# A change to a kernel

A Trainium2 kernel in raw Bass for eight cores. Each change is traced through the code before it is run; then its result is given, and at the end why.

## The inputs

From the reference program:

~~~python
kernel_name = 'mk_decoder_preln_d4_seqx_r8_9e159d'
~~~

The reference program's inputs, by name, type and shape, before any split over the cores:

~~~text
x: float32 [8, 256, 128]
ctx_1024: float32 [8, 64, 128]
mask_1xSxS2_if1: int32 [1, 256, 64]
L0_attn_Wq: float32 [128, 128]
L0_attn_Wk: float32 [128, 128]
L0_attn_Wv: float32 [128, 128]
L0_attn_Wo: float32 [128, 128]
L0_attn_norm_w: float32 [16]
L0_xattn_Wq: float32 [128, 128]
L0_xattn_bq: float32 [128]
L0_xattn_Wk: float32 [128, 128]
L0_xattn_bk: float32 [128]
L0_xattn_Wv: float32 [128, 128]
L0_xattn_bv: float32 [128]
L0_xattn_Wo: float32 [128, 128]
L0_xattn_bo: float32 [128]
L0_ffn_weight: float32 [128, 128]
L0_ffn_bias: float32 [128]
L1_attn_W_kv: float32 [128, 32]
L1_attn_g_kv: float32 [32]
L1_attn_W_kdec: float32 [32, 128]
L1_attn_W_vdec: float32 [32, 128]
L1_attn_W_q: float32 [128, 64]
L1_attn_W_qdec: float32 [64, 128]
L1_attn_W_krope: float32 [128, 512]
L1_attn_W_qrope: float32 [64, 512]
L1_attn_W_o: float32 [128, 128]
L1_ffn_centroids: float32 [16, 128]
L1_ffn_expert_biases: float32 [16]
L1_ffn_Wr: float32 [16, 128, 128]
L1_ffn_br: float32 [16, 128]
L1_ffn_Ws: float32 [2, 128, 128]
L1_ffn_bs: float32 [2, 128]
L2_attn_q_proj_weight: float32 [128, 128]
L2_attn_k_proj_weight: float32 [128, 128]
L2_attn_v_proj_weight: float32 [128, 128]
L2_attn_o_proj_weight: float32 [128, 128]
L2_xattn_Wq: float32 [128, 128]
L2_xattn_bq: float32 [128]
L2_xattn_Wk: float32 [128, 128]
L2_xattn_bk: float32 [128]
L2_xattn_Wv: float32 [128, 128]
L2_xattn_bv: float32 [128]
L2_xattn_Wo: float32 [128, 128]
L2_xattn_bo: float32 [128]
L2_ffn_router_w: float32 [64, 128]
L2_ffn_e_bias: float32 [64]
L2_ffn_gate_w: float32 [64, 128, 64]
L2_ffn_up_w: float32 [64, 128, 64]
L2_ffn_down_w: float32 [64, 64, 128]
L2_ffn_sh_gate_w: float32 [128, 256]
L2_ffn_sh_up_w: float32 [128, 256]
L2_ffn_sh_down_w: float32 [256, 128]
L3_attn_wq: float32 [128, 128]
L3_attn_wk: float32 [128, 128]
L3_attn_wv: float32 [128, 128]
L3_attn_wo: float32 [128, 128]
L3_attn_norm1_w: float32 [128]
L3_attn_norm2_w: float32 [128]
L3_attn_w1: float32 [512, 128]
L3_attn_w2: float32 [128, 512]
L3_attn_w3: float32 [512, 128]
L3_xattn_Wq: float32 [128, 128]
L3_xattn_bq: float32 [128]
L3_xattn_Aq: float32 [16, 128]
L3_xattn_Bq: float32 [128, 16]
L3_xattn_Wf: float32 [256, 128]
L3_xattn_bf: float32 [256]
L3_xattn_Af: float32 [16, 128]
L3_xattn_Bf: float32 [256, 16]
L3_xattn_Wp: float32 [128, 128]
L3_xattn_bp: float32 [128]
L3_xattn_Ap: float32 [16, 128]
L3_xattn_Bp: float32 [128, 16]
L3_ffn_Wr: float32 [8, 128]
L3_ffn_W1: float32 [8, 512, 128]
L3_ffn_b1: float32 [8, 512]
L3_ffn_W2: float32 [8, 128, 512]
L3_ffn_b2: float32 [8, 128]
~~~

## The kernel

This version passes the check below. Parts that the changes do not touch are left out, as marked.

~~~python
from contextlib import ExitStack, contextmanager
import numpy as np
import concourse.bass as bass
from concourse import mybir
F32 = mybir.dt.float32
F32R = mybir.dt.float32r
BF16 = mybir.dt.bfloat16
I32 = mybir.dt.int32
ALU = mybir.AluOpType
ACT = mybir.ActivationFunctionType
X = mybir.AxisListType.X
ds = bass.ds
P = 128
ALL = 8
# ... lines 15 to 17 left out
ALL_TILES = ALL * T
# ... lines 19 to 125 left out
def linear_attention_and_cross(nc, net):
    H, D, G = 8, 16, 2
    J = H // G
    DUO, FIRST = 2, 4
# ... lines 130 to 132 left out
    CROSS, TT, PREPARE = ALL // DUO, DUO * T, ALL
# ... lines 134 to 137 left out
    with layer(nc, net, "l0a") as (sem, sb):
# ... lines 139 to 153 left out
        x_kT, x_vT, key_map = sb("x_kT", [P, ALL * C]), sb("x_vT", [P, ALL * C]), sb("key_map", [P, ALL * C])
        key_bias, masked_bias, row_keep = sb("key_bias", [P, ALL * C]), sb("masked_bias", [P, ALL, T, C]), sb("row_keep", [P, CROSS, TT, C])
        values = sb("values", [C, ALL, P])
# ... lines 157 to 174 left out
        kv_psum, kq_psum, kv_ready, kq_ready = sem("kv_psum"), sem("kq_psum"), sem("kv_ready"), sem("kq_ready")
# ... lines 176 to 180 left out
        V_READS, KQ_READS = 3, 3
# ... lines 182 to 187 left out
        kv_ps, w_ps = ps[:, 7, 0:3 * P], ps[:, 6, 0:3 * P]
        amax_ps = ps[:, 5, 0:P]
        ctx_ps, x_k_ps, x_v_ps, map_ps, bias_ps, values_ps = ps[:, 0, :], ps[:, 1, :], ps[:, 2, :], ps[:, 3, :], ps[:, 0, :], ps[0:C, 1:3, :]
        def x_hT_ps(c):
            return ps[:, 6 + c % 2, :]
        def x_s_ps(c):
            return ps[:, (0, 3)[c % 2], 0:TT * C]
        def x_pT_ps(c):
            return ps[0:C, 1 + c % 2, :]
        def x_y_ps(c):
            return ps[:, 4 + c % 2, :]
        with nc.Block(no_gpsimd_drain=True) as block:
            @block.gpsimd
            def _(pool):
                pool.memset(net.zeros_bf[:], 0.0).then_inc(zeroed, 1)
                pool.memset(v1[:], 0.0).then_inc(cleared, 1)
                pool.memset(state[:], 0.0).then_inc(cleared, 1)
                pool.wait_ge(cleared, 2)
                def counts(b):
                    pool.wait_ge(scaled, 1 if T * (b + 1) <= FIRST else 2)
                    if b > 1:
                        pool.wait_ge(o_psum, b - 1)
                    pool.tensor_copy(v1[:, b % 2, :, :, D:E1], net.rstd[:, b * T:(b + 1) * T].unsqueeze(2).unsqueeze(3).to_broadcast([P, T, H, 1])).then_inc(counted, 1)
                for b in range(2):
                    counts(b)
                for b in range(ALL):
                    duo = b // DUO
                    rows = slice(b % DUO * T * H, (b % DUO + 1) * T * H)
                    pool.wait_ge(raw_ready, b + 1)
                    if duo > 1:
                        pool.wait_ge(rms_step, rms_steps * (duo - 1))
                    pool.tensor_tensor(sq[:, duo % 2, rows], raw[:, duo % 2, rows], raw[:, duo % 2, rows], ALU.mult).then_inc(squared, 1)
                    if b + 2 < ALL:
                        counts(b + 2)
                    if b == 2:
                        make_constants(pool, net, made)
                    if b % DUO == DUO - 1:
                        pool.wait_ge(rms_step, rms_steps * (duo + 1))
                        pool.wait_ge(onT_psum, duo)
                        pool.tensor_tensor(on[:], raw[:, duo % 2, :, 0:D], rms[:].unsqueeze(2).to_broadcast([P, ROWS, D]), ALU.mult).then_inc(on_ready, 1)
                both = [m[:].unsqueeze(1).to_broadcast([P, DUO, T, C]) for m in (keep, penalty)]
                pool.wait_ge(mask_ready, 2)
                pool.wait_ge(map_ready, 2)
                for c in range(CROSS):
                    own = slice(DUO * c, DUO * (c + 1))
                    bias = key_bias[:, DUO * c * C:DUO * (c + 1) * C].rearrange("p (j c) -> p j c", j=DUO).unsqueeze(2).to_broadcast([P, DUO, T, C])
                    pool.tensor_tensor(masked_bias[:, own], bias, both[0], ALU.mult).then_inc(bias_step, 1)
                    pool.wait_ge(bias_step, c + 1)
                    pool.tensor_tensor(masked_bias[:, own], masked_bias[:, own], both[1], ALU.add).then_inc(masked_ready, 1)
                    pool.wait_ge(x_norm_step, norm_steps(EARLY) + (norm_steps(TT) if c == CROSS - 1 else 0))
                    scale = net.rstd[:, c * TT:(c + 1) * TT].rearrange("p (j t) -> p j t", j=DUO).unsqueeze(3).to_broadcast([P, DUO, T, C])
                    pool.tensor_tensor(row_keep[:, c].rearrange("p (j t) c -> p j t c", j=DUO), scale, both[0], ALU.mult).then_inc(keep_ready, 1)
                pool.wait_ge(ctx_ready, 1)
                for j in range(2):
                    pool.tensor_copy(net.ctxT2[:, :, j * C:(j + 1) * C], net.ctxT[:, 0:B * C].rearrange("p (b c) -> p b c", c=C)).then_inc(doubled, 1)
                for c in range(CROSS):
                    pool.wait_ge(x_tail_step, 3 * TT * (c + 1))
                    if c > 1:
                        pool.wait_ge(ends_ready, c - 1)
                    tiles = slice(c * TT, (c + 1) * TT)
                    pool.tensor_tensor(x_centred[:, c % 2], net.x[:, tiles, :], net.mean[:, tiles].unsqueeze(2).to_broadcast([P, TT, P]),
                                       ALU.subtract).then_inc(row_centred, 1)
                pool.wait_ge(doubled, 2)
            @block.tensor
            def _(pe):
                pe.wait_ge(zeroed, 1)
                keep_warm(pe, net, 14)
                pe.wait_ge(net.loaded["L0_attn"], 16)
                pe.wait_ge(centring_ready, 1)
                pe.matmul(w_ps[:, 0:2 * P], centring[:], w["Wkv"], start=True, stop=True)
                pe.matmul(w_ps[:, 2 * P:3 * P], centring[:], w["Wq"], start=True, stop=True).then_inc(w_psum, 1)
                w_k, w_kv, w_v, w_q = W[:, 0:P], W[:, 0:2 * P], W[:, P:2 * P], W[:, 2 * P:3 * P]
                def state_turn(b):
                    if b == 0:
                        pe.wait_ge(amax_ready, 1)
                        pe.transpose(amax_ps, amax[:].to_broadcast([P, P]), ident).then_inc(amax_psum, 1)
                    pe.wait_ge(counted, b + 1)
                    pe.wait_ge(kq_ready, KQ_READS * (b + 1))
                    pe.wait_ge(kv_ready, V_READS * (b + 1))
                    pe.matmul(state_ps.rearrange("p (h e) -> p h e", e=E1), k0[:, b % 2], v1[:, b % 2, 0, :, 0:E1],
                              start=True, stop=True).then_inc(state_psum, 1)
                def diagonal_turn(b):
                    pe.wait_ge(s_ready, T * b)
                    for t in range(T):
                        tokens = slice(t * P, (t + 1) * P)
                        for c in range(2):
                            for i in range(4):
# ... lines 275 to 280 stand in the diff
                    pe.wait_ge(oT_ready, b + 1)
                    pe.wait_ge(raw_ready, b)
                    if b > DUO:
                        pe.wait_ge(tail_step, tail_steps * ((b - 1) // DUO - 1) + 1)
                    for t in range(T):
                        for g in range(G):
                            last = pe.transpose(oTT_ps[:, (t * G + g) * P:(t * G + g + 1) * P],
                                                oT[:, g * S + t * P:g * S + (t + 1) * P], ident)
                    last.then_inc(oTT_psum, 1)
                def project_turn(b):
                    pe.wait_ge(w_ready, 1)
                    pe.wait_ge(net.loaded[f"xT{b * X_LOADS // ALL}"], 16)
                    pe.wait_ge(kv_ready, V_READS * b)
                    tokens = [slice((b * T + t) * P, (b * T + t + 1) * P) for t in range(T)]
                    both = slice(b * S, (b + 1) * S)
                    pe.matmul(kv_ps[:, 0:2 * P], net.xT[:, tokens[0]], w_kv, start=True, stop=True)
                    pe.matmul(kv_ps[:, 2 * P:3 * P], net.xT[:, tokens[1]], w_v, start=True, stop=True).then_inc(kv_psum, 1)
                    pe.wait_ge(state_ready, b)
                    pe.matmul(kq_ps[:, 0:S], w_k, net.xT[:, both], start=True, stop=True)
                    pe.matmul(kq_ps[:, S:2 * S], w_q, net.xT[:, both], start=True, stop=True).then_inc(kq_psum, 1)
                def output_turn(b):
                    def products(g, t):
                        for j in range(J):
                            last = pe.matmul(o_ps[32 * j:32 * j + 32, g * S + t * P:g * S + (t + 1) * P], v1[:, b % 2, t, g * J + j, :],
                                             sT[:, t, g * J + j, :], start=(t == 0), stop=(t == 0 or g == G - 1))
                        return last
                    pe.wait_ge(oT_ready, b)
                    pe.wait_ge(s_ready, T * b + 1)
                    for g in range(G):
                        products(g, 0)
                    pe.wait_ge(state_ready, b + 1)
                    for g in range(G):
                        pe.matmul(o_ps[:, g * S + P:(g + 1) * S], state[:, g * J:(g + 1) * J, :].rearrange("p j e -> p (j e)"), q[:, b % 2, P:S],
                                  start=(g == 0), stop=False)
                    pe.wait_ge(s_ready, T * b + 2)
                    for g in range(G):
                        last = products(g, 1)
                    last.then_inc(o_psum, 1)
                def columns_turn(b):
                    if b % DUO == DUO - 1:
                        duo = b // DUO
                        pe.wait_ge(on_ready, duo + 1)
                        pe.wait_ge(raw_ready, min(b + 2, ALL))
                        for t in range(DUO * T):
                            last = pe.transpose(onT_ps[:, t * P:(t + 1) * P], on[:, t * H:(t + 1) * H, :].rearrange("p h d -> p (h d)"), ident)
                        last.then_inc(onT_psum, 1)
                def final_turn(b):
                    if b % DUO == DUO - 1:
                        pe.wait_ge(wo_ready, 1)
                        pe.wait_ge(onT_ready, b // DUO + 1)
                        for t in range(DUO * T):
                            last = pe.matmul(y_ps[:, t * P:(t + 1) * P], onT[:, t * P:(t + 1) * P], Wo[:], start=True, stop=True)
                        last.then_inc(y_psum, 1)
                def context_turn(_):
                    pe.wait_ge(net.loaded["ctx"], 16)
                    pe.wait_ge(net.loaded["L0_xattn"], 16)
                    pe.wait_ge(s_ready, T * ALL)
                    for n in range(ALL * C // P):
                        last = pe.transpose(ctx_ps[:, n * P:(n + 1) * P], net.ctx[:, n, :], ident)
                    last.then_inc(ctx_psum, 1)
                    pe.wait_ge(ctx_ready, 1)
                    pe.matmul(x_k_ps, wx["Wk"], net.ctxT[:], start=True, stop=True).then_inc(x_kv_psum, 1)
                    pe.matmul(x_v_ps, wx["Wv"], net.ctxT[:], start=True, stop=True).then_inc(x_kv_psum, 1)
                def map_turn(_):
                    pe.wait_ge(x_k_ready, 1)
                    pe.wait_ge(q_centred, 3)
                    pe.matmul(map_ps, WqT[:], x_kT[:], start=True, stop=True).then_inc(map_psum, 1)
                    pe.matmul(bias_ps, wx["bq"].to_broadcast([P, P]), x_kT[:], start=True, stop=True).then_inc(map_psum, 1)
                def values_turn(_):
                    pe.wait_ge(x_v_ready, 1)
                    for b in range(ALL):
                        last = pe.matmul(values_ps[:, b // 4, (b % 4) * P:(b % 4 + 1) * P], x_vT[:, b * C:(b + 1) * C], wx["Wo"], start=True, stop=True)
                    last.then_inc(values_psum, 1)
                def x_input_turn(c):
                    pe.wait_ge(tail_step, tail_steps * c + 1)
                    if c > 1:
                        pe.wait_ge(x_hT_ready, c - 1)
                    if c == 0:
                        pe.wait_ge(state_ready, ALL)
                    if c == 1:
                        pe.wait_ge(kv_ready, V_READS * ALL)
                    for t in range(TT):
                        last = pe.transpose(x_hT_ps(c)[:, t * P:(t + 1) * P], net.x[:, c * TT + t, :], ident)
                    last.then_inc(x_hT_psum, 1)
                def x_score_turn(c):
                    if c == 0:
                        pe.wait_ge(map_ready, 2)
                    if c > 1:
                        pe.wait_ge(x_s_step, 2 * (c - 2) + 1)
                    keep_warm(pe, net, FILL if c else 0, (0, 3)[c % 2])
                    pe.wait_ge(x_hT_ready, c + 1)
                    for t in range(TT):
                        own = slice((DUO * c + t // T) * C, (DUO * c + t // T + 1) * C)
                        last = pe.matmul(x_s_ps(c)[:, t * C:(t + 1) * C], x_hT[:, c % 2, t * P:(t + 1) * P], key_map[:, own], start=True, stop=True)
                    last.then_inc(x_s_psum, 1)
                def x_probs_turn(c):
                    if c == 0:
                        pe.wait_ge(values_ready, 1)
                    if c > 1:
                        pe.wait_ge(x_pT_ready, c - 1)
                    keep_warm(pe, net, FILL, 1 + c % 2)
                    pe.wait_ge(x_p_ready, TT * (c + 1))
                    for t in range(TT):
                        last = pe.transpose(x_pT_ps(c)[:, t * P:(t + 1) * P], x_p[:, c % 2, t, :], ident)
                    last.then_inc(x_pT_psum, 1)
                def x_output_turn(c):
                    if c == 0:
                        pe.wait_ge(oT_ready, ALL)
                    if c == 1:
                        pe.wait_ge(tail_step, tail_steps * CROSS)
                    if c > 1:
                        pe.wait_ge(x_tail_step, 3 * TT * (c - 2) + TT)
                    keep_warm(pe, net, FILL, 4 + c % 2)
                    pe.wait_ge(x_pT_ready, c + 1)
                    for t in range(TT):
# ... lines 396 to 402 stand in the diff
            @block.scalar
            def _(act):
                def rows_turn(b):
                    duo = b // DUO
                    act.wait_ge(oTT_psum, b + 1)
                    if duo > 1:
                        act.wait_ge(on_ready, duo - 1)
                    act.copy(raw[:, duo % 2, b % DUO * T * H:(b % DUO + 1) * T * H],
                             oTT_ps.rearrange("p (h e) -> p h e", e=32)[:, :, 0:E1]).then_inc(raw_ready, 1)
                def project_turn(b):
                    def values():
                        act.wait_ge(kv_psum, b + 1)
                        act.wait_ge(scaled, 1 if T * (b + 1) <= FIRST else 2)
                        for t in range(T):
                            n = b * T + t
                            act.activation(v1[:, b % 2, t, :, 0:D], kv_ps[:, (t + 1) * P:(t + 2) * P].rearrange("p (h d) -> p h d", h=H), ACT.Copy,
                                           scale=rstd_squared[:, n:n + 1]).then_inc(kv_ready, 1)
                        act.copy(k0[:, b % 2], kv_ps[:, 0:P]).then_inc(kv_ready, 1)
                    if b > 0:
                        values()
                    act.wait_ge(kq_psum, b + 1)
                    for c in range(2):
                        act.activation(kz[:, b % 2, c, :], kq_ps[:, 0:S], ACT.Copy, scale=w["of_side"][:, c:c + 1]).then_inc(kq_ready, 1)
                    act.copy(q[:, b % 2], kq_ps[:, S:2 * S]).then_inc(kq_ready, 1)
                    if b == 0:
                        values()
                def output_turn(b):
                    act.wait_ge(o_psum, b + 1)
                    act.copy(oT[:], o_ps).then_inc(oT_ready, 1)
                def columns_turn(b):
                    if b % DUO == DUO - 1:
                        act.wait_ge(onT_psum, b // DUO + 1)
                        act.copy(onT[:], onT_ps).then_inc(onT_ready, 1)
                act.wait_ge(w_psum, 1)
                act.copy(W[:], w_ps).then_inc(w_ready, 1)
                act.wait_ge(net.loaded["L0_attn"], 16)
                act.activation(Wo[:], w["Wo"], ACT.Copy, scale=w["norm_w"]).then_inc(wo_ready, 1)
                act.wait_ge(cleared, 2)
                def context_turn(_):
                    act.wait_ge(ctx_psum, 1)
                    act.copy(net.ctxT[:], ctx_ps).then_inc(ctx_ready, 1)
                    act.wait_ge(net.loaded["L0_xattn"], 16)
                    act.wait_ge(x_kv_psum, 1)
                    act.activation(x_kT[:], x_k_ps, ACT.Identity, bias=wx["bk"]).then_inc(x_k_ready, 1)
                    act.wait_ge(x_kv_psum, 2)
                    act.activation(x_vT[:], x_v_ps, ACT.Identity, bias=wx["bv"]).then_inc(x_v_ready, 1)
                def map_turn(_):
                    act.wait_ge(map_psum, 1)
                    act.mul(key_map[:], map_ps, x_scale).then_inc(map_ready, 1)
                    act.wait_ge(map_psum, 2)
                    act.mul(key_bias[:], bias_ps, x_scale).then_inc(map_ready, 1)
                def x_input_turn(c):
                    act.wait_ge(x_hT_psum, c + 1)
                    if c > 1:
                        act.wait_ge(x_s_psum, c - 1)
                    act.copy(x_hT[:, c % 2], x_hT_ps(c)).then_inc(x_hT_ready, 1)
                def x_score_turn(c):
                    act.wait_ge(max_ready, c + 1)
                    if c > 1:
                        act.wait_ge(x_pT_psum, c - 1)
                        act.wait_ge(inverted, c - 1)
                    for t in range(TT):
                        act.activation(x_p[:, c % 2, t, :], x_s[:, c % 2, t, :], ACT.Exp, bias=nmax[:, c % 2, t:t + 1],
                                       accum_out=total[:, c % 2, t:t + 1]).then_inc(x_p_ready, 1)
                def x_probs_turn(c):
                    act.wait_ge(x_pT_psum, c + 1)
                    if c > 1:
                        act.wait_ge(x_y_psum, c - 1)
                    act.copy(x_pT[:, c % 2], x_pT_ps(c)).then_inc(x_pT_ready, 1)
                in_turns(act, [(-PREPARE - 3, x_probs_turn, CROSS),
                               (-1, rows_turn, ALL), (-PREPARE, context_turn, 1), (1, project_turn, ALL),
                               (-PREPARE - 1, map_turn, 1), (-PREPARE - 1, x_input_turn, CROSS),
                               (-2, columns_turn, ALL), (0, output_turn, ALL),
                               (-PREPARE - 2, x_score_turn, CROSS)])
            @block.vector
            def _(dve):
                dve.wait_ge(net.loaded["ident"], 16)
                dve.tensor_scalar(centring[:], ident, -1.0 / P, None, ALU.add).then_inc(centring_ready, 1)
                def scales(some, before):
                    norm_scales(dve, net, norm_step, some, before)
                    dve.wait_ge(norm_step, before + norm_steps(some.stop - some.start))
                    dve.tensor_scalar(floor[:, some], net.norm_a[:, some], LN_EPS, None, ALU.mult).then_inc(moments, 1)
                    dve.tensor_tensor(rstd_squared[:, some], net.rstd[:, some], net.rstd[:, some], ALU.mult).then_inc(scaled, 1)
                def statistics(first, last):
                    for n in range(first, last):
                        if n % (ALL_TILES // X_LOADS) == 0:
                            dve.wait_ge(net.loaded[f"x{n * X_LOADS // ALL_TILES}"], 16)
                        dve.bn_stats(net.stats[:, n, :], net.x[:, n, :]).then_inc(moments, 1)
                statistics(0, FIRST)
                dve.wait_ge(moments, FIRST)
                scales(slice(0, FIRST), 0)
                dve.wait_ge(net.loaded["L0_ffn"], 16)
                dve.tensor_reduce(amax[:], w8, X, ALU.max, apply_absolute_value=True).then_inc(amax_ready, 1)
                quantising = Steps(dve, quant_step, 0, SCALE_STEPS + 1 + QUANT_STEPS)
                dve.wait_ge(net.loaded["L0_attn"], 16)
                dve.wait_ge(cleared, 2)
                def scales_turn(b):
                    if b == 0:
                        statistics(FIRST, ALL_TILES)
                        dve.wait_ge(moments, ALL_TILES + 1)
                        scales(slice(FIRST, ALL_TILES), norm_steps(FIRST))
                        dve.wait_ge(moments, ALL_TILES + 2)
                def quantise_turn(b):
                    if b == 0:
                        dve.wait_ge(amax_psum, 1)
                        quantising.done(dve.tensor_reduce(amax_all[:], amax_ps, X, ALU.max))
                    elif b == 3:
                        quantising.settle()
                        fp8_scale(quantising, amax_all[:], w_scale[:], net.w_inverse[:])
                        quantising.done(dve.tensor_scalar(w_scaled[:], w8, w_scale[:], None, ALU.mult))
                        quantising.settle()
                        quantise(quantising, w_scaled[:], w_power[:], net.w_quantised[:])
                        quantising.close()
                def state_turn(b):
                    dve.wait_ge(state_psum, b + 1)
                    dve.wait_ge(o_psum, b)
                    dve.tensor_tensor(state[:, :, 0:E1], state_ps.rearrange("p (h e) -> p h e", e=E1),
                                      w["of_head16"].unsqueeze(2).to_broadcast([P, H, E1]), ALU.mult).then_inc(state_ready, 1)
                def diagonal_turn(b):
                    dve.wait_ge(s_psum, b + 1)
# ... lines 523 to 528 stand in the diff
                    duo = b // DUO
                    own = Steps(dve, rms_step, duo, rms_steps)
                    dve.wait_ge(squared, DUO * (duo + 1))
                    dve.wait_ge(on_ready, duo)
                    own.done(dve.tensor_reduce(var[:], sq[:, duo % 2, :, 0:D], X, ALU.add))
                    lowest = floor[:, duo * DUO * T:(duo + 1) * DUO * T].unsqueeze(2).to_broadcast([P, DUO * T, H])
                    own.done(dve.scalar_tensor_tensor(den[:].rearrange("p (n h) -> p n h", h=H), sq[:, duo % 2, :, D].rearrange("p (n h) -> p n h", h=H),
                                                      LN_EPS, lowest, ALU.mult, ALU.max))
                    own.settle()
                    own.done(dve.scalar_tensor_tensor(var[:], var[:], 1.0 / D, den[:], ALU.mult, ALU.add))
                    own.settle()
                    inverse_root(own, var[:], rms[:], tmp[:])
                    own.close()
                def final_turn(b):
                    if b % DUO == DUO - 1:
                        duo = b // DUO
                        own = Steps(dve, tail_step, duo, tail_steps)
                        dve.wait_ge(y_psum, duo + 1)
                        residual(own, net, duo, y_ps.rearrange("p (t d) -> p t d", d=P), DUO * T)
                        own.close()
                def x_scales(some, before):
                    norm_scales(dve, net, x_norm_step, some, before)
                def early_scales_turn(_):
                    dve.wait_ge(counted, ALL)
                    dve.wait_ge(tail_step, tail_steps * (CROSS - 1))
                    x_scales(slice(0, EARLY), 0)
                def mask_turn(_):
                    dve.wait_ge(net.loaded["mask"], 16)
                    dve.tensor_scalar(keep[:], net.mask[:], 0, None, ALU.not_equal).then_inc(mask_ready, 1)
                    dve.wait_ge(mask_ready, 1)
                    dve.tensor_scalar(penalty[:], keep[:], -1.0, 1.0e9, ALU.add, ALU.mult).then_inc(mask_ready, 1)
                def centre_turn(_):
                    dve.wait_ge(net.loaded["L0_xattn"], 16)
                    dve.bn_stats(q_mean[:, 0:6], wx["WqT"]).then_inc(q_centred, 1)
                    dve.wait_ge(q_centred, 1)
                    dve.bn_aggr(q_mean[:, 6:8], q_mean[:, 0:6]).then_inc(q_centred, 1)
                    dve.wait_ge(q_centred, 2)
                    dve.tensor_scalar(WqT[:], wx["WqT"], q_mean[:, 6:7], None, ALU.subtract).then_inc(q_centred, 1)
                def late_scales_turn(_):
                    dve.wait_ge(tail_step, tail_steps * CROSS)
                    x_scales(slice(EARLY, ALL_TILES), norm_steps(EARLY))
                def values_turn(_):
                    dve.wait_ge(values_psum, 1)
                    dve.tensor_tensor(values[:], values_ps.rearrange("c a (b d) -> c (a b) d", d=P),
                                      wx["bo"][0:C].unsqueeze(1).to_broadcast([C, ALL, P]), ALU.add).then_inc(values_ready, 1)
                def x_score_turn(c):
                    own = Steps(dve, x_s_step, c, 2)
                    by_row = x_s[:, c % 2].rearrange("p t c -> p (t c)")
                    dve.wait_ge(x_s_psum, c + 1)
                    dve.wait_ge(keep_ready, c + 1)
                    if c > 1:
                        dve.wait_ge(x_p_ready, TT * (c - 1))
                    own.done(dve.tensor_tensor(by_row, x_s_ps(c), row_keep[:, c].rearrange("p t c -> p (t c)"), ALU.mult))
                    own.settle()
                    dve.wait_ge(masked_ready, c + 1)
                    own.done(dve.tensor_tensor(by_row, by_row, masked_bias[:, DUO * c:DUO * (c + 1)].rearrange("p b t c -> p (b t c)"), ALU.add))
                    own.settle()
                    own.close()
                    dve.tensor_reduce(nmax[:, c % 2], x_s[:, c % 2], X, ALU.max, negate=True).then_inc(max_ready, 1)
                def x_final_turn(c):
                    dve.wait_ge(x_p_ready, TT * (c + 1))
                    dve.reciprocal(x_rden[:], total[:, c % 2, :]).then_inc(inverted, 1)
                    dve.wait_ge(inverted, c + 1)
                    dve.wait_ge(x_y_psum, c + 1)
                    own = Steps(dve, x_tail_step, c, 3 * TT)
                    for t in range(TT):
                        rows = net.x[:, c * TT + t, :]
                        own.done(dve.scalar_tensor_tensor(rows, x_y_ps(c)[:, t * P:(t + 1) * P], x_rden[:, t:t + 1], rows, ALU.mult, ALU.add))
                    for t in range(TT):
                        dve.wait_ge(x_tail_step, own.turn * own.per_turn + t + 1)
                        own.done(dve.bn_stats(net.stats[:, c * TT + t, :], net.x[:, c * TT + t, :]))
                    for t in range(TT):
                        dve.wait_ge(x_tail_step, own.turn * own.per_turn + TT + t + 1)
                        own.done(dve.bn_aggr(net.moments[:, c * TT + t, :], net.stats[:, c * TT + t, :]))
                    own.close()
                def ffn_scales(some, before):
                    own = Steps(dve, f_norm_step, 1, before)
                    v = net.norm_a[:, some]
                    own.done(dve.tensor_scalar(v, net.var[:, some], 1.0, LN_EPS, ALU.mult, ALU.add))
                    own.settle()
                    inverse_root(own, v, net.rstd[:, some], net.norm_b[:, some])
                def early_ffn_turn(_):
                    dve.wait_ge(x_tail_step, 3 * EARLY)
                    dve.wait_ge(keep_ready, CROSS)
                    ffn_scales(slice(0, EARLY), 0)
                def late_ffn_turn(_):
                    dve.wait_ge(x_tail_step, 3 * ALL_TILES)
                    ffn_scales(slice(EARLY, ALL_TILES), 1 + ROOT_STEPS)
                def x_ends_turn(c):
                    dve.wait_ge(row_centred, c + 1)
# ... lines 619 to 625 stand in the diff
SLOT = P // 2
EXPAND_AT = (1, 2, 4)
def in_turn(eng, steps, turns=B):
    leads = [lead for lead, _ in steps]
    for b in range(-max(0, *leads), turns - min(0, *leads)):
        for lead, step in steps:
            if 0 <= b + lead < turns:
                step(b + lead)
def is_first(b):
    return isinstance(b, int) and b == 0
RANK_Q, RANK_KV, ROPE, RANK_EPS = 64, 32, 32, 1e-6
def head_attention(nc, net, name, rows, pair_rope=False, latent=False):
    NARROW, WIDE = slice(0, P), slice(P, S)
    w = net.weights[name]
    ident, ident_bf = net.ident, net.ident_bf
    of_lane, ones_bf = net.of_lane, net.ones_bf
    scale = (D8 + (ROPE if latent else 0)) ** -0.5
    ps = net.psum
    with layer(nc, net, name) as (sem, sb):
        h, hT = sb("h", [P, T, P]), sb("hT", [P, S])
        qT, kT = sb("qT", [P, S]), sb("kT", [P, S])
        qz, kz = sb("qz", [P, 4, S]), sb("kz", [P, 4, S])
        p = sb("p", [P, 3, H16, P])
        nmax, rest = sb("nmax", [P, 4, H16]), sb("rest", [P, T, H16])
        mz = sb("mz", [P, T, 4 * P], BF16)
        oT = sb("oT", [P, T, 4 * P])
        rden, o = sb("rden", [P, T, H16, 1]), sb("o", [P, T, H16, D8])
        onT = sb("onT", [P, T, P])
        v1, mparts = net.v1, net.mparts
        if pair_rope:
            turned, across = sb("turned", [P, 2, S]), sb("across", [P, 2, S])
            W = sb("W", [P, 5, P])
            scaled = sem("scaled")
            q_w, q_across, k_w, k_across, v_w = (W[:, n, :] for n in range(5))
        elif latent:
            low, low_sq = sb("low", [P, S]), sb("low_sq", [P, T, RANK_KV])
            kv, kvT = sb("kv", [P, T, RANK_KV]), sb("kvT", [RANK_KV, S])
            power, power_root, power_tmp = sb("power", [P, T]), sb("power_root", [P, T]), sb("power_tmp", [P, T])
            Wkv = sb("Wkv", [RANK_KV, 2 * P])
            turned, across = sb("turned", [P, 2, 4, S]), sb("across", [P, 2, 4, S])
            q_rope, k_rope = sb("q_rope", [P, 4, S]), sb("k_rope", [P, 4, S])
            scaled, kv_psum, low_psum, low_ready, squared = sem("scaled"), sem("kv_psum"), sem("low_psum"), sem("low_ready"), sem("squared")
            root_step, kv_ready, kvT_psum, kvT_ready = sem("root_step"), sem("kv_ready"), sem("kvT_psum"), sem("kvT_ready")
            rope_psum, turned_ready, roped = sem("rope_psum"), sem("turned_ready"), sem("roped")
        else:
            q_w, k_w, v_w = w["Wq"], w["Wk"], w["Wv"]
        norm_step, h_ready, hT_psum, hT_ready = sem("norm_step"), sem("h_ready"), sem("hT_psum"), sem("hT_ready")
        k_psum, q_psum, v_psum = sem("k_psum"), sem("q_psum"), sem("v_psum")
        rope_step, q_ready, k_ready, kz_ready, qz_ready, v_ready = (
            sem("rope_step"), sem("q_ready"), sem("k_ready"), sem("kz_ready"), sem("qz_ready"), sem("v_ready"))
        s1_psum, s1_read, m_step, mT_psum, mz_ready = sem("s1_psum"), sem("s1_read"), sem("m_step"), sem("mT_psum"), sem("mz_ready")
        s2_psum, s2_read, o_psum, oT_ready, oTT_psum = sem("s2_psum"), sem("s2_read"), sem("o_psum"), sem("oT_ready"), sem("oTT_psum")
        inverted, on_ready, onT_psum, onT_ready, y_psum = sem("inverted"), sem("on_ready"), sem("onT_psum"), sem("onT_ready"), sem("y_psum")
        kept, tail_step = sem("kept"), sem("tail_step")
        hT_ps, q_ps, k_ps, v_ps = ps[:, 4, 0:S], ps[:, 5, :], ps[:, 6, :], ps[:, 7, 0:T * P]
        if latent:
            hT_ps, q_ps, k_ps, v_ps = ps[:, 6, 0:S], ps[:, 0, :], ps[:, 2, :], ps[:, 3, 0:T * P]
            kv_ps, low_ps, kvT_ps = ps[:, 5, 0:T * RANK_KV], ps[:, 7, 0:S], ps[0:RANK_KV, 1, 0:S]
            rope_ps = tuple(tuple(ps[:, at:at + 2, :].rearrange("p a (g s) -> p (a g) s", s=S) for at in banks) for banks in ((0, 2), (6, 4)))
        mT_ps = ps[:, 7, :].bitcast(BF16)[:, 0:4 * P]
        out_ps = (ps[:, 1, :], ps[:, 0, :])
        rows_ps = (ps[:, 3, :], ps[:, 2, :])
        cols_ps, y_ps = (ps[:, 5, 0:P], ps[:, 4, 0:P]), (ps[:, 7, 0:P], ps[:, 6, 0:P])
        def lane(i):
            return slice(32 * i, 32 * i + 32)
        with nc.Block(no_gpsimd_drain=True) as block:
            @block.gpsimd
            def _(pool):
                if latent:
                    pool.wait_ge(turned_ready, 2)
                    pool.tensor_tensor(k_rope[:], turned[:, 0], across[:, 0], ALU.add).then_inc(roped, 1)
                pool.wait_ge(q_ready, 1)
                pool.tensor_tensor(qz[:], qT[:].unsqueeze(1).to_broadcast([P, 4, S]), of_lane.unsqueeze(2).to_broadcast([P, 4, S]),
                                   ALU.mult).then_inc(qz_ready, 1)
                if pair_rope:
                    for t in range(T):
                        pool.tensor_scalar(net.y[:, t, :], net.x[:, t, :], net.mean[:, t:t + 1], net.rstd[:, t:t + 1],
                                           ALU.subtract, ALU.mult).then_inc(kept, 1)
            @block.tensor
            def _(pe):
# ... lines 706 to 747 left out
                def rows_turn(t):
# ... lines 749 to 832 left out
                rows_turn(1)
                rows_turn(0)
# ... lines 835 to 1755 left out
def quantised_linear(nc, net):
# ... lines 1757 to 1759 left out
    with layer(nc, net, "L0_ffn") as (sem, sb):
# ... lines 1761 to 1775 left out
        with nc.Block(no_gpsimd_drain=True) as block:
# ... lines 1777 to 1802 left out
            def _(dve):
# ... lines 1804 to 1815 left out
                def quantise_turn(b):
# ... lines 1817 to 1832 left out
                in_turn(dve, [(1, quantise_turn), (0, final_turn)], TURNS)
# ... lines 1834 to 1868 left out
def prologue(nc, net, held):
# ... lines 1870 to 1876 left out
    net.ctxT = keep("ctxT", [P, ALL * C], F32)
# ... lines 1878 to 1886 left out
def program(nc, inputs, fields, out, names=tuple(LAYERS)):
    with ExitStack() as held:
# ... lines 1889 to 1903 left out
        net.ctx = held.enter_context(nc.sbuf_tensor("ctx", [P, ALL * C // P, P], F32))
# ... lines 1905 to 2095 left out
~~~

## The check

Each version is built for the chip and then run in the instruction-level simulator with its race detector on. The run must end, and the outputs must be finite and agree with the reference within bounds. A version can fail by a data race, a semaphore race, a deadlock, NaN or inf, wrong values, a read of memory that it has not written, or a refusal by the build. The simulator fills memory that was never written with NaN and refuses most reads of bytes that still belong to an earlier tile. The race detector takes semaphore waits and drains, with what follows from them, as order. Queue order serves between TensorE's matmuls and transposes, except in the row-tile case below; on another engine it does not order a compute instruction's write after an earlier compute instruction's read, whatever the distance. It also counts as data races, when nothing orders them, two engines on one PSUM bank and 32-partition quadrant, reads included; two matmuls from different row tiles of one tiling mode into one bank and quadrant; and two Pool instructions in which different Q7 cores both read or both write the same 16 partitions, the cores being counted from each operand's start partition. A wait on an engine's compute instruction covers its earlier compute instructions. Most reads of SBUF or PSUM bytes last written under another tensor's name are refused, padding included.

## Change 1, to the kernel above

~~~diff
--- before.py
+++ after.py
@@ -275,6 +275,13 @@
                                 last = pe.matmul(ps[:, i, (2 * t + c) * P:(2 * t + c + 1) * P], kz[lane(i), b % 2, c, tokens], q[lane(i), b % 2, tokens],
                                                  start=True, stop=True)
                     last.then_inc(s_psum, 1)
+                def open_turn(b):
+                    if b == 0:
+                        diagonal_turn(b)
+                        state_turn(b)
+                    else:
+                        state_turn(b)
+                        diagonal_turn(b)
                 def rows_turn(b):
                     if b == 0:
                         pe.wait_ge(quant_step, 1)
@@ -396,7 +403,7 @@
                         last = pe.matmul(x_y_ps(c)[:, t * P:(t + 1) * P], x_pT[:, c % 2, t * P:(t + 1) * P], values[:, DUO * c + t // T, :], start=True, stop=True)
                     last.then_inc(x_y_psum, 1)
                 in_turns(pe, [(-PREPARE - 2, x_score_turn, CROSS), (-PREPARE - 3, x_probs_turn, CROSS),
-                              (0, state_turn, ALL), (0, diagonal_turn, ALL), (-1, rows_turn, ALL),
+                              (0, open_turn, ALL), (-1, rows_turn, ALL),
                               (-PREPARE, context_turn, 1), (1, project_turn, ALL), (-PREPARE - 1, map_turn, 1), (-PREPARE - 1, x_input_turn, CROSS),
                               (-2, columns_turn, ALL), (-PREPARE - 1, values_turn, 1), (0, output_turn, ALL), (-2, final_turn, ALL),
                               (-PREPARE - 3, x_output_turn, CROSS)])
@@ -523,6 +530,13 @@
                     for t in range(T):
                         dve.tensor_tensor(sT[:, t].rearrange("p (a c) s -> p a c s", c=2), scores(t),
                                           tril_kq.unsqueeze(1).unsqueeze(1).to_broadcast([P, 4, 2, P]), ALU.mult).then_inc(s_ready, 1)
+                def open_turn(b):
+                    if b == 0:
+                        diagonal_turn(b)
+                        state_turn(b)
+                    else:
+                        state_turn(b)
+                        diagonal_turn(b)
                 def rows_turn(b):
                     if b % DUO != DUO - 1:
                         return
@@ -619,7 +633,7 @@
                     dve.tensor_reduce(net.ends[:, c * TT:(c + 1) * TT], x_centred[:, c % 2], X, ALU.max, apply_absolute_value=True).then_inc(ends_ready, 1)
                 in_turns(dve, [(-PREPARE - 2, x_score_turn, CROSS), (-PREPARE - 2, late_scales_turn, 1), (-PREPARE - CROSS - 3, late_ffn_turn, 1), (-PREPARE - 4, x_ends_turn, CROSS),
                                (-PREPARE - 3, x_final_turn, CROSS), (-PREPARE - CROSS - 1, early_ffn_turn, 1),
-                               (0, state_turn, ALL), (0, diagonal_turn, ALL), (0, quantise_turn, ALL), (0, scales_turn, ALL), (-PREPARE, early_scales_turn, 1), (-1, rows_turn, ALL),
+                               (0, open_turn, ALL), (0, quantise_turn, ALL), (0, scales_turn, ALL), (-PREPARE, early_scales_turn, 1), (-1, rows_turn, ALL),
                                (-PREPARE, mask_turn, 1), (-PREPARE + 1, centre_turn, 1), (-PREPARE - 1, values_turn, 1), (-2, final_turn, ALL)])
 H16, D8 = 16, 8
 PAIRS = H16 // 2
~~~

### Trace

1. The hunks in order.
 - Hunk 1 (tensor queue) defines `open_turn(b)`. For b = 0 it calls `diagonal_turn` and then `state_turn`; for b > 0 it keeps the old order. It touches PSUM banks 0 to 3 (`ps[:, i, ...]`), `amax_ps` in bank 5, `state_ps`, the buffers `kz`, `q`, `k0`, `v1`, and the semaphores `s_psum`, `amax_psum`, `state_psum`.
 - Hunk 2 replaces the two entries at lead 0 in the tensor list by one `open_turn` at lead 0.
 - Hunk 3 (vector queue) defines the same `open_turn`. It touches `sT`, `state`, `s_ready`, `state_ready`.
 - Hunk 4 replaces the two vector entries by `open_turn`.
 - No new buffer, semaphore, shape or operand appears.

2. Does the merged entry change anything for b > 0? In both lists the two old entries stood next to each other at the same lead, so nothing ran between them. For b = 1, a middle b = 4 and the last b = 7 the calls are `state_turn(b)` and then `diagonal_turn(b)`, the old sequence exactly. The `else:` branch closes it; only b = 0 differs.

3. Issue order on the tensor queue for the first trips, taking `in_turns` to add each lead to the turn as the printed `in_turn` does (its own body is left out). In turn -1 only lead 1 lands in range, so `project_turn(0)` runs. It waits `w_ready` >= 1, the load of `xT`, `kv_ready` >= 0 and `state_ready` >= 0, and ends with the `kq_ps` matmuls and `kq_psum` = 1. In turn 0 the `x_score` and `x_probs` leads of -10 and -11 are out of range, so `open_turn(0)` comes next, now starting with `diagonal_turn(0)`.

4. What does `diagonal_turn(0)` wait for? Its first line is `pe.wait_ge(s_ready, T * b)`, which is `s_ready` >= 0 and passes at once. The body is visible in full with the hunk's context: loops over t, c and i, then `last = pe.matmul(ps[:, i, ...], kz[lane(i), b % 2, c, tokens], q[lane(i), b % 2, tokens], ...)`, then `last.then_inc(s_psum, 1)`. There is no other wait inside it. It reads all of `kz[:, 0]` and `q[:, 0]`: two values of t, two of c, four lanes.

5. Who writes those bytes? On the scalar queue, `project_turn(0)` does `act.wait_ge(kq_psum, b + 1)`, then two activations into `kz[:, 0, c, :]`, each with `.then_inc(kq_ready, 1)`, and `act.copy(q[:, b % 2], kq_ps[:, S:2 * S]).then_inc(kq_ready, 1)`. So `kq_ready` = 3 is the sign that `kz[:, 0]` and `q[:, 0]` are complete, matching `KQ_READS = 3`. The Pool memsets cover `net.zeros_bf`, `v1` and `state`, not these two.

6. Where does the tensor queue wait on `kq_ready`? In the printed turns the only line is in `state_turn`: `pe.wait_ge(kq_ready, KQ_READS * (b + 1))`. Before the change, `state_turn(0)` ran first, so this wait at 3 stood ahead of the diagonal's reads on the same queue. After it, for b = 0, the wait is issued behind the sixteen diagonal matmuls.

7. Could some earlier wait imply it? The tensor queue's waits so far are `zeroed`, the `L0_attn` load, `centring_ready`, `w_ready` 1, the `xT` load, and zeros on `kv_ready`, `state_ready` and `s_ready`. `w_ready` comes from the scalar copy `act.copy(W[:], w_ps)`, which precedes the `kz` activations on that queue and so says nothing about them. The scalar writes can begin only after `kq_psum` reaches 1, which the matmul just in front of the diagonal raises.

8. Is the reverse direction ordered, with the reads before the writes? The scalar engine waits `kq_psum` >= 1, raised before the diagonal is issued. Before writing `kz[:, 0]` it waits on nothing that the diagonal raises: `s_psum` is awaited by the vector engine. So the write of `kz` and `q` and the diagonal's reads are unordered both ways. The Trainium skill's overview page states that engines run in parallel and synchronize only through semaphores, so the scalar engine's instruction does not hold the tensor queue. This is a genuine read/write race.

9. What values would arrive? The first matmul can start straight after the `kq_ps` matmul, while the scalar activation must still see the semaphore and run. The ScalarE page gives about 280 ns plus 0.83 ns per element for an activation with a pointer scale, so 256 columns take some 490 ns and `q` lands only after two of these. The reads therefore meet bytes not yet written, which hold NaN in the simulator if no one filled them before. The conflict on the same bytes exists whatever the values are.

10. PSUM for the moved diagonal: banks 0 to 3, lane i in bank i, so different row tiles go to different banks. `amax_ps` is bank 5, `kv_ps` bank 7, `w_ps` bank 6. The lines giving `kq_ps` and `state_ps` are left out, so nothing is claimed for them. The finding does not need them.

11. Does the reorder hang? Vector `open_turn(0)` waits `s_psum` >= 1, raised by the tensor diagonal with no unmet wait, then gives `s_ready` += 2 over t = 0 and 1. It then waits `state_psum` >= 1. Tensor `state_turn(0)` waits `amax_ready` (raised before the vector list begins), `counted` >= 1, `kq_ready` >= 3 and `kv_ready` >= 3, all fed by Pool and scalar work that does not wait on the vector's state turn. No cycle forms. `state_ready` still reaches 1 before `output_turn(0)` needs it, and `quantise_turn(0)` finds `amax_psum` raised.

12. Does the vector reorder race by itself? `sT` and `state` are separate buffers, and each turn carries its own waits: `dve.wait_ge(s_psum, b + 1)` and `dve.wait_ge(state_psum, b + 1)`. That side is sound.

13. Weighing: the diagonal of b = 0 reads `kz[:, 0]` and `q[:, 0]` ahead of the only wait on `kq_ready`, on every schedule. The race detector should name tensor reads against scalar writes of `kz` or `q`. NaN from unwritten bytes, or a refused read of them, is the second way the same fault may be met. The forecast is a data race.

Verdict before the run: it fails with a data race (chance of passing: 3 in 100).

### Result

The version read memory that it had not written, or went out of bounds.

~~~text
RuntimeError: Attempt to read data for sbuf tensor l0a_kz (id: 57) accessed memory that's uninitialized
~~~

## Trying a fix

Steps 4 to 7 found this fault: the message's `l0a_kz` (id 57) is `kz`, read unwritten by `diagonal_turn(0)`. The repair must supply `kq_ready` >= 3 ahead of those reads; placed in `diagonal_turn`, it keeps the new order and leaves `counted` and `kv_ready` behind.

~~~diff
--- before.py
+++ after.py
@@ -269,4 +269,5 @@
                 def diagonal_turn(b):
                     pe.wait_ge(s_ready, T * b)
+                    pe.wait_ge(kq_ready, KQ_READS * (b + 1))
                     for t in range(T):
                         tokens = slice(t * P, (t + 1) * P)
~~~

At b = 0 the count of 3 covers both `kz` activations and the `q` copy. They need `kq_psum` = 1, already raised, so no cycle forms. For b > 0 `state_turn(b)` has already waited for the same count. `state_ps` is still written behind `kq_ready`. The remaining risk is a bank conflict in left-out lines that the uninitialized read hid; since the other waits stay in their turns, passing is likely. Chance of passing: 90 in 100.

The patched version passed the check.

The pass confirms that the one added wait removes the unwritten read, and no second fault showed; the patched version was not run on a chip. The patch cures the fault: it gives back only the diagonal's start ahead of `kq_ready` >= 3, which was the fault, and keeps it ahead of the waits on `counted` and `kv_ready`. For b > 0 the wait repeats one already met. Which banks `state_ps` and `kq_ps` take stands in left-out lines, so that they do not conflict rests on the pass alone.

## Why change 1 failed

The rule comes from the code and the overview page: engines run in parallel and only a semaphore orders them, so a read of bytes that another engine writes needs a wait ahead of it on its own queue, on the producer's count or on one from which that count follows. In the kernel before the change `state_turn(0)` ran first and gave that wait. On a chip the same unordered read can take stale SBUF bytes and give wrong scores (not run).

The trace in hindsight. Step 13 went wrong in its ranking, with its forecast of a data race and its "NaN from unwritten bytes, or a refused read of them, is the second way the same fault may be met". Steps 4 to 9 had the cause, but the ranking assumed that a race report comes ahead of the refused read, without testing it. Step 9 itself reached "The reads therefore meet bytes not yet written", and step 5 had found that the Pool memsets skip `kz`; together they pointed to the refused read.

Step 11's claim of no hang and step 12's on the vector side agree with the pass of the patched version, which keeps that order.

To carry over. When a turn is moved ahead of the one that held a queue's only wait on a producer, check whether the moved reads are the buffer's first; if the producer starts only after an instruction just ahead on that queue, expect an unwritten read to be met first.
